# A change to a kernel

A Trainium2 kernel in raw Bass. Each change is traced through the code before it is run; then its result is given, and at the end why.

## The inputs

From the reference program:

~~~python
kernel_name = 'mk_recurrent_d2_jaxref_r8_cf61c7'
~~~

The reference program's inputs, by name, type and shape:

~~~text
L0_attn_x: float32 [1, 1024, 512]
L0_attn_Wqk_w: float32 [128, 512]
L0_attn_Wqk_b: float32 [128]
L0_attn_Wv_w: float32 [64, 512]
L0_attn_Wv_b: float32 [64]
L0_attn_Wo_w: float32 [512, 64]
L0_attn_Wo_b: float32 [512]
L0_ffn_W_base: float32 [512, 512]
L0_ffn_b_base: float32 [512]
L0_ffn_W_router: float32 [8, 512]
L0_ffn_A: float32 [8, 16, 512]
L0_ffn_B: float32 [8, 512, 16]
L1_attn_Wq: float32 [4096, 512]
L1_attn_Wk: float32 [1024, 512]
L1_attn_Wv: float32 [1024, 512]
L1_attn_Wo: float32 [512, 4096]
L1_attn_q_norm_w: float32 [128]
L1_attn_k_norm_w: float32 [128]
L1_ffn_w_up_codes: int32 [704512]
L1_ffn_w_up_absmax: float32 [11008]
L1_ffn_b_up: float32 [1376]
L1_ffn_w_up_lora_a: float32 [512, 16]
L1_ffn_w_up_lora_b: float32 [16, 1376]
L1_ffn_w_down_codes: int32 [704512]
L1_ffn_w_down_absmax: float32 [11008]
L1_ffn_b_down: float32 [512]
L1_ffn_w_down_lora_a: float32 [1376, 16]
L1_ffn_w_down_lora_b: float32 [16, 512]
~~~

## The kernel

This version passes the check below. Parts that the changes do not touch are left out, as marked.

~~~python
import math
import numpy as np
import concourse.bass as bass
from concourse import mybir
from contextlib import ExitStack
F32 = mybir.dt.float32
F32R = mybir.dt.float32r
I32 = mybir.dt.int32
ALU = mybir.AluOpType
ACT = mybir.ActivationFunctionType
AX = mybir.AxisListType
P = 128
TOK, D = 1024, 512
NT, KT = TOK // P, D // P
H0, E0 = 8, 8
NEXP, RANK0 = 8, 16
HKV, GRP, HD = 8, 4, 128
FF, RANK1 = 1376, 16
FT = -(-FF // P)
# ... lines 20 to 28 left out
UNITS, HEADS = 4, 4
NBX = UNITS * NT
W_H, W_L = 0, 5120
WOUT = KT * 768
QT = 10240
KTR = 12288
VN = 14336
PT = 16384
# ... lines 37 to 48 left out
C_BUP = C_QKW + 2
C_SLOPE = C_BUP + FT
C_ISL = C_SLOPE + HKV * GRP
C_EXP = C_ISL + HKV * 5
NCONST = C_EXP + 9
# ... lines 54 to 72 left out
DELTA_AT = {0: (3,), 1: (4,), 2: (5,), 3: (6,), 4: (7,), 5: (8,), 6: (9, 10)}
QK_FIRST = ((0, 0), (2, 0), (2, 1))
QK_THEN = ((1, 0), (3, 0), (3, 1), (0, 1), (1, 1))
T_A = {}
for _x in ([("QK",) + x for x in QK_FIRST] + [("VAR", t) for t in range(NT)] + [("QK",) + x for x in QK_THEN]):
# ... lines 78 to 84 stand in the diff
    FILL += [("B", _t, 0), ("B", _t, 1), ("X", _t), ("B", _t, 2), ("B", _t, 3), ("HN", _t)]
FILL_X = 24
PAIRS = 16
PAIRS_PRE = 2
def pair(n):
# ... lines 90 to 93 left out
HIGH_AT = {22: ("K", 0, 0), 23: ("K", 0, 1), 26: ("Q", 0, 0), 27: ("Q", 0, 1), 29: ("Q", 0, 2), 30: ("Q", 0, 3)}
LOW_AT = {24: ("K", 0, 0), 25: ("K", 0, 1), 27: ("Q", 0, 0), 28: ("Q", 0, 1), 30: ("Q", 0, 2), 31: ("Q", 0, 3)}
def token_items(s, first, last):
    return [(kind, s - d) for d, kind in enumerate(("OS", "OH", "WO", "LS", "LA", "XT")) if first <= s - d < last]
def head_items(s):
    return token_items(s, 0, EARLY) if s >= 0 else []
def unit_items(x):
# ... lines 101 to 103 left out
    seq = [("ST", 0)] + maxima[0]
# ... lines 105 to 109 left out
M_AT = {("SH", 0): 0}
# ... lines 111 to 113 left out
        M_AT[_i] = _k
# ... lines 115 to 119 left out
STEPS = NT * HKV
# ... lines 121 to 123 left out
def block_of(n):
    return ORDER[n % NT]
def slot_items(n):
    j = n % NT
    nk = block_of(n) + 1
    s1, s2, kv = n + 1 < STEPS, n + 2 < STEPS, n + NT < STEPS
    seq = []
# ... lines 131 to 167 left out
    else:
# ... lines 169 to 186 left out
        put("WO")
# ... lines 188 to 191 left out
        weights("Q", 2, 3)
        keys(5, 6, 7)
    put("QK", when=s2)
    ffn(STEPS - 2, ("FH", 0))
    ffn(STEPS - 1, ("FH", 1), "UP")
    put("E", "DB")
    ffn(STEPS - 2, ("FL", 0))
# ... lines 199 to 223 stand in the diff
S_BASE = S_PRO + 4
W_BASE = len(W_AT)
PV_BASE = UNITS * NT
OT_BASE = 0
EX_PRO = 0
EX_BASE = EX_PRO + 4
C_PRO = {("K", 0, 0): 0, ("K", 0, 1): 1, ("Q", 0, 0): 2, ("Q", 0, 1): 3, ("Q", 0, 2): 4, ("Q", 0, 3): 5,
         ("K", 1, 0): 6, ("K", 1, 1): 7}
def _tables():
    t, s, w, pv = T_BASE, S_BASE, W_BASE, PV_BASE
    c = len(C_PRO)
    sq = 8
    at = {}
# ... lines 237 to 268 left out
AT, T_LAST, S_END, W_END, PV_END, NCHUNK = _tables()
# ... lines 270 to 278 left out
def at(g, i, name):
    if isinstance(g, int):
        return AT[LOOP * g + i, name]
    step = AT[LOOP + i, name] - AT[i, name] if i >= 0 else AT[2 * LOOP + i, name] - AT[LOOP + i, name]
    return g * step + AT[i, name]
# ... lines 284 to 289 left out
def hold(eng, sem, value, passed):
    eng.wait_ge(sem, value)
    if not isinstance(value, int):
        eng.sem_inc(passed, 1)
class Tally:
    def __init__(self, eng, sem, passed):
        self.eng, self.sem, self.passed, self.base, self.n = eng, sem, passed, 0, 0
    def done(self, ins):
        ins.then_inc(self.sem, 1)
        self.n += 1
    def settle(self):
        hold(self.eng, self.sem, self.base + self.n, self.passed)
    def link(self, ins):
        self.done(ins)
        self.settle()
# ... lines 305 to 307 left out
def program(nc, x, w0, w1, codes, absmax, lora, consts, rows, rel, out):
    with ExitStack() as ctx:
        def sb(name, shape, dt=F32):
            return ctx.enter_context(nc.sbuf_tensor(name, shape, dt))
        def sem(name):
            return ctx.enter_context(nc.semaphore(name))
        x1_dram = nc.dram_tensor("x1_scratch", (TOK, D), F32, kind="Internal").ap()
        wd_dram = nc.dram_tensor("dequantised", (P, FT * 1024), F32, kind="Internal").ap()
        XT = sb("XT", [P, 2, KT, TOK], F32R)
# ... lines 317 to 322 left out
        REL = sb("REL", [P, TOK])
        RAW = sb("RAW", [P, 2, RAWC])
        QN = sb("QN", [P, 5 * HD])
        VS = sb("VS", [P, 4, HD])
        DQ = sb("DQ", [P, 4, DQN])
        C = sb("C", [P, NCONST])
        JUNK = sb("JUNK", [P, 10, HD], mybir.dt.bfloat16)
        NM = sb("NM", [P, 8])
        SM = sb("SM", [P, 8])
        RI = sb("RI", [P, 8])
        SQ = sb("SQ", [P, 2, 5])
        SQB = sb("SQB", [P, 2, 5])
        SQC = sb("SQC", [P, 2, 5])
        INV = sb("INV", [P, 2, 5])
        SLC = sb("SLC", [P, 4])
        QKW = sb("QKW", [P, 2])
        ST = sb("ST", [P, 2, 6])
# ... lines 340 to 345 stand in the diff
        MS = sb("MS", [P, 5])
        BQ = sb("BQ", [P, 4])
        RS = sb("RS", [P, 2, 8])
        ON = sb("ON", [P, 2, P])
        LA = DQ[:, :, :].rearrange("p a n -> p (a n)")
        HN = LA[:, 0:1024]
        ROWS = LA[:, 1536:1536 + NROWS]
# ... lines 353 to 355 left out
        XS = [PBF[:, t * D:(t + 1) * D] for t in range(4)]
        XN = [PBF[:, (4 + t) * D:(5 + t) * D] for t in range(4)]
        TMP = [PBF[:, (8 + t) * D:(9 + t) * D] for t in range(4)]
        PT0 = [PBF[:, k * HEADS * D:(k + 1) * HEADS * D] for k in range(2)]
        VF = K2F[:, 0:2048].rearrange("p (b h e) -> p b h e", b=NT, h=H0)
        X1 = [REL[:, 0:D], REL[:, D:2 * D], QN[:, 0:D], VS[:, :, :].rearrange("p a n -> p (a n)")] + XS
        X1N = [TMP[2], TMP[3], TMP[2], TMP[3]] + XN
        KN = [QN[:, 4 * HD:5 * HD]] + [K2F[:, 3072 + k * P:3200 + k * P] for k in range(3)]
# ... lines 364 to 370 left out
        S = [ctx.enter_context(nc.psum_tensor(f"S{k}", [P, 1024], F32)) for k in range(2)]
        T = [ctx.enter_context(nc.psum_tensor(f"T{k}", [P, 512], F32)) for k in range(2)]
        VB = ctx.enter_context(nc.psum_tensor("VB", [P, 512], F32))
        WB = ctx.enter_context(nc.psum_tensor("WB", [P, 512], F32))
# ... lines 375 to 386 left out
        t_full = sem("t_full")
        t_act = sem("t_act")
        t_free = sem("t_free")
        m_full = sem("m_full")
        m_free = sem("m_free")
        s_full = sem("s_full")
        s_free = sem("s_free")
        w_full = sem("w_full")
        w_free = sem("w_free")
        pv_done = sem("pv_done")
# ... lines 397 to 408 left out
        st_exp = sem("st_exp")
        sums_ready = sem("sums_ready")
        on_ready = sem("on_ready")
        vf_clear = sem("vf_clear")
        exp_done = sem("exp_done")
        probs_ready = sem("probs_ready")
        w_high = sem("w_high")
        split = sem("split")
# ... lines 417 to 423 stand in the diff
        var_ready = sem("var_ready")
        rstd_ready = sem("rstd_ready")
# ... lines 426 to 431 stand in the diff
        row_exp = sem("row_exp")
        y_ready = sem("y_ready")
        y_tanh = sem("y_tanh")
        gate_done = sem("gate_done")
# ... lines 436 to 459 left out
        def kv(group, off, n):
            return R[:, KTR + off:KTR + off + n] if group % 2 == 0 else K2[:, off:off + n]
        def kvf(group, off, n):
            return kv(group, off, n).bitcast(F32)
        def w1_view(kind, k, base):
            a, n = w1_place(kind, k)
            if kind != "K":
                return r(base + a, n)
            return r(base + k * 1536, 1536).rearrange("p (k n) -> p k n", k=2)[:, :, 512:768]
        def raw_view(kind, q):
            v = RAW[:, q % 2, 0:512]
            return v.rearrange("p (k n) -> p k n", k=2) if kind == "K" else v
        def y_psum(u):
            if u in (4, 5):
# ... lines 474 to 479 stand in the diff
            return tile((FW_HI, FW_LO)[half][j])[:, kt * P:(kt + 1) * P]
        def down_weights(half, j):
            return tile((FW_HI, FW_LO)[half][j])[:, 512:1024]
        def delta_bank(j, down):
            return VB if down and j >= 2 else WB
        def r(off, n, p=P):
            return R[0:p, off:off + n]
# ... lines 487 to 489 left out
        def _(sp):
            sp.dma_start(C[:, :], consts).then_inc(in_const, 16)
# ... lines 492 to 502 left out
            for t in range(4, NT):
                sp.wait_ge(xn_ready, t - 3)
# ... lines 505 to 637 left out
            row = (FT - 1) * 1024 + 512
# ... lines 639 to 654 left out
                sp.wait_ge(out_y[tt], 32)
        @block.gpsimd
        def _(pool):
            e = nc.gpsimd
            ch = Tally(pool, p_chain, p_passed)
# ... lines 660 to 670 stand in the diff
                ch.link(e.tensor_tensor(RI[:, k:k + 1], SM[:, k:k + 1], C[:, C_EXP + 5:C_EXP + 6], ALU.pow))
                e.tensor_scalar(pb(m, a, 0, L), pb(m, a, 0, L), RI[:, k:k + 1], scale,
                                ALU.mult, ALU.mult).then_inc(probs_ready, 1)
            def inverse_rms(g, m, count, n):
                k = m % 2
                hold(pool, squares, count, p_passed)
                ch.link(e.tensor_scalar(SQB[:, k, 0:n], SQ[:, k, 0:n], 1.0 / HD, RMS_EPS, ALU.mult, ALU.add))
                ch.link(e.tensor_tensor(SQC[:, k, 0:n], SQB[:, k, 0:n], C[:, C_EXP:C_EXP + n], ALU.pow))
                e.tensor_tensor(INV[:, k, 0:n], SQC[:, k, 0:n], C[:, bass.ds(g * 5 + C_ISL, n)], ALU.mult)\
                    .then_inc(inv_ready, 1)
            def inverse_k(b):
                hold(pool, squares0, b + 1, p_passed)
                ch.link(e.tensor_scalar(SQK[:, 1, b:b + 1], SQK[:, 0, b:b + 1], 1.0 / HD, RMS_EPS, ALU.mult, ALU.add))
                e.tensor_tensor(SQK[:, 2, b:b + 1], SQK[:, 1, b:b + 1], C[:, C_EXP:C_EXP + 1], ALU.pow)\
                    .then_inc(k0_inv, 1)
# ... lines 686 to 690 left out
            e.memset(C[FF % P:P, C_BUP + FT - 1:C_BUP + FT], 1.0).then_inc(pad_set, 1)
# ... lines 692 to 695 left out
            for q in range(W0_VAR):
                src, hi, lo, n = L0_CHUNKS[q]
                low_half(q, hi, lo, n)
                rstd(3 + q)
            for q in range(W0_VAR, NL0):
                src, hi, lo, n = L0_CHUNKS[q]
# ... lines 702 to 714 left out
            for t in range(NT):
                hn = HN[:, t * P:(t + 1) * P].rearrange("p (n r) -> p n r", r=RANK0)
                weight = RT[:, 7, t * NEXP:(t + 1) * NEXP].unsqueeze(2).to_broadcast([P, NEXP, RANK0])
                e.tensor_tensor(hn, hn, weight, ALU.mult).then_inc(hn_ready, 1)
            def shift0(u):
# ... lines 720 to 722 left out
                hi = r(PT, 16)
                ch.link(e.tensor_copy(hi, MX[:, :]))
                hi = hi.bitcast(F32).rearrange("p (b h) -> p b h", b=4)
# ... lines 726 to 728 left out
            def add_bias0(t):
                hold(pool, w_free, W_AT["F", t] + 1, p_passed)
                g = G[:, t * D:(t + 1) * D]
                e.tensor_tensor(g, g, ROWS[:, R_BB:R_BB + D], ALU.add).then_inc(y_ready, 1)
            def gate0(t):
# ... lines 734 to 736 left out
                e.tensor_tensor(g, g, TMP[t % 2], ALU.add).then_inc(gate_done, 1)
            def w1_low(kind, group, k):
# ... lines 739 to 741 left out
                e.tensor_tensor(w1_view(kind, k, W_L), raw_view(kind, q), w1_view(kind, k, W_H).bitcast(F32),
                                ALU.subtract).then_inc(split, 1)
            def add_x(t):
                hold(pool, w_free, W_AT["WO", t] + 1, p_passed)
                hold(pool, in_x[t % 4], 16 * (t // 4 + 3), p_passed)
                e.tensor_tensor(X1[t], X1[t], G[:, t * D:(t + 1) * D], ALU.add).then_inc(x1_ready, 1)
            pool.wait_ge(in_rows, 16)
            for x in range(NBX):
# ... lines 750 to 753 left out
                for it in unit_items(x):
                    if it[0] == "MM" and it[2] == PAIRS - 1:
                        shift0(it[1])
                    elif it[0] == "HN":
                        add_bias0(it[1])
                        if it[1]:
                            gate0(it[1] - 1)
                    elif it[0] == "WO":
# ... lines 762 to 777 stand in the diff
                divide(0, a, P, EX_PRO + a + 1, 1.0)
            def slot(g, i):
                n0 = g * LOOP + i
                known = LOOP * g + i if isinstance(g, int) else i
                L = block_of(i + 1) * P + P
                for it in slot_items(known):
                    if it == "V":
                        b, group = (i - 1) % NT, (i - 1) // NT + 1
                        hold(pool, t_act, at(g, i - 1, "PKV") + 1, p_passed)
                        hold(pool, pv_done, g * 72 + (PV_BASE + (i - 1) // NT * 36), p_passed)
# ... lines 788 to 815 left out
            def add_x1(u):
# ... lines 817 to 820 left out
                e.tensor_tensor(xx, xx, G[:, u * D:(u + 1) * D], ALU.add).then_inc(out_done, 1)
# ... lines 822 to 826 left out
        def _(act):
            e = nc.scalar
            act.wait_ge(in_const, 16)
            def high_xt(k, t):
                act.wait_ge(t_full, k + 1)
                e.activation(XT[:, 0, :, t * P:(t + 1) * P], T[k % 2][:, :].rearrange("p (k n) -> p k n", k=KT),
                             ACT.Copy).then_inc(t_act, 1)
# ... lines 834 to 840 left out
            def qk_halves(i, blk, bank):
                if i >= 2:
                    act.wait_ge(t_free, T_A[("QK",) + (QK_FIRST + QK_THEN)[i - 2]] + 1)
                e.activation(TMP[2 + i % 2], bank[:, :], ACT.Identity, bias=BQ[:, blk:blk + 1],
                             scale=MS[:, 2:3] if blk < 2 else MS[:, 4:5]).then_inc(qk_part, 1)
# ... lines 846 to 868 left out
            def exp0(x, p):
# ... lines 870 to 872 left out
                e.activation(PT0[x % 2][:, p * 1024:(p + 1) * 1024], S[p][:, :], ACT.Exp).then_inc(st_exp, 1)
            def high_hn(t):
                k = M_AT["X", t]
                act.wait_ge(m_full, k + 1)
                if t >= 2:
                    act.wait_ge(w_full, W_AT["F", t - 2] + 1)
                e.activation(r(OT + t % 2 * 256, P), T[k % 2][:, 0:P], ACT.Copy).then_inc(m_high, 1)
            def tanh0(t):
# ... lines 881 to 883 left out
                e.activation(TMP[t % 2], G[:, t * D:(t + 1) * D], ACT.Tanh, scale=0.5).then_inc(y_tanh, 1)
            def sums0(u):
                act.wait_ge(pv_done, (u + 1) * NT)
                if u == 3:
                    act.wait_ge(m_full, M_AT["X", NT - 1] + 1)
                e.activation(SUMS[u], VB[:, :], ACT.Copy).then_inc(sums_ready, 1)
            def w1_high(kind, group, k):
                q = QL1 + C_PRO[kind, group, k]
                act.wait_ge(in_raw[q % 2], 16 * (q // 2 + 1))
                e.activation(w1_view(kind, k, W_H), raw_view(kind, q), ACT.Copy).then_inc(w_high, 1)
            def high_on(t, k, full, high):
                act.wait_ge(full, k + 1)
                if t >= 2:
                    act.wait_ge(w_full, W_AT["WO", t - 2] + 1)
                e.activation(r(PT + 1024 + t % 2 * 256, P), T[k % 2][:, 0:P], ACT.Copy).then_inc(high, 1)
            for x in range(NBX):
                for it in unit_items(x):
# ... lines 901 to 904 left out
                    elif it[0] == "HN":
                        t = it[1]
                        act.wait_ge(w_full, W_AT["F", t] + 1)
                        e.activation(G[:, t * D:(t + 1) * D], WB[:, :], ACT.Copy).then_inc(w_free, 1)
                    elif it[0] == "B" and it[2] == 2:
                        tanh0(it[1] - 1)
                    elif it[0] == "OH":
                        high_on(it[1], M_AT[it], m_full, m_high)
                    elif it[0] == "XT":
                        k, t = M_AT[it], it[1]
                        act.wait_ge(m_full, k + 1)
                        e.activation(XT[:, 0, :, t * P:(t + 1) * P], T[k % 2][:, :].rearrange("p (k n) -> p k n", k=KT),
                                     ACT.Copy).then_inc(m_high, 1)
                if x in HIGH_AT:
                    w1_high(*HIGH_AT[x])
                if x and x % NT == 0:
                    sums0(x // NT - 1)
# ... lines 922 to 933 stand in the diff
                e.activation(VS[:, (m - 2) % 4, :], tk[:, HD:2 * HD], ACT.Copy).then_inc(t_act, 1)
            def high_q(m, tq, bq):
                act.wait_ge(t_full, tq)
                e.activation(r(QT + m % 2 * 1024, 512), bq[:, :], ACT.Copy, scale=QKW[:, 0:1]).then_inc(t_act, 1)
            def high_k(group, b, tk, bk):
                act.wait_ge(t_full, tk)
                e.activation(kv(group, b * P, P), bk[:, 0:P], ACT.Copy, scale=QKW[:, 1:2]).then_inc(t_act, 1)
            def exp1(m, a, L, count):
                act.wait_ge(s_free, count)
# ... lines 943 to 976 stand in the diff
                for ln in todo.get((jj, part), ()):
                    chunk = g * 4 + i // 4
                    to = {0: 1, 4: 2}.get(ln, 3)
                    if ln == 0:
                        act.wait_ge(in_codes, (chunk + 1) * 16)
                        act.wait_ge(out_dq, chunk * 16 + 16)
                    if ln > 1 and to == 3:
                        act.wait_ge(line_used, chunk * 6 + {2: 1, 3: 2, 5: 3, 6: 4, 7: 5}[ln])
                    if ln == 1:
                        act.wait_ge(dq_scaled, chunk + 1)
                    sc, bi = LINES[ln]
                    e.activation(DQ[:, to, :], CODES, ACT.Copy, scale=sc, bias=bi).then_inc(line, 1)
            def slot(g, i):
                known = LOOP * g + i if isinstance(g, int) else i
                n0 = g * LOOP + i
                L = block_of(i + 1) * P + P
                for it in slot_items(known):
                    if it[0] == "T":
                        kb = it[1]
                        c = at(g, i, ("PV", kb))
                        act.wait_ge(t_full, at(g, i, it) + 1)
                        act.wait_ge(pv_done, c - 2)
                        e.activation(r(PT + AT[i, ("PV", kb)] % 3 * 1024, 512), T[AT[known, it] % 2][:, :],
                                     ACT.Copy).then_inc(t_act, 1)
# ... lines 1001 to 1007 stand in the diff
                    elif it == "PKV":
                        if known == 0:
                            act.wait_ge(out_x1[3], 16)
                        squares_k(i + 2, at(g, i, "PKV") + 1, T[AT[known, "PKV"] % 2])
                    elif it == "QK":
                        high_q(i + 2, at(g, i, "QT") + 1, T[AT[known, "QT"] % 2])
                        if (known, "KT") in AT:
                            high_k(i // NT + 1, i % NT, at(g, i, "KT") + 1, T[AT[known, "KT"] % 2])
                    elif it == "E":
                        act.wait_ge(pv_done, at(g, i, ("PV", block_of(i))) + 1)
                        e.activation(r(OT + i % 2 * 1024, 512), VB[:, :], ACT.Copy).then_inc(ot_high, 1)
                    elif it[0] == "CH":
# ... lines 1020 to 1024 left out
                        elif c == 0:
                            act.wait_ge(t_full, at(g, i - 1, "WO") + 1)
                        act.wait_ge(in_raw[(QL1 + AT[known, it]) % 2], raw_count(g, i, it))
                        e.activation(w1_view(kind, c, W_H), raw_view(kind, QL1 + AT[known, it]), ACT.Copy).then_inc(w_high, 1)
                    elif it[0] == "FA":
# ... lines 1030 to 1032 left out
                        e.activation(r(dst, n, STACK), T[AT[known, it] % 2][0:STACK, 0:n], ACT.Copy).then_inc(t_act, 1)
                    elif it == "FB":
                        act.wait_ge(in_lora, 16 * 12)
                        e.activation(r(BU, FT * P, STACK), RAWF[0:STACK, 0:FT * P], ACT.Copy).then_inc(stack_high, 1)
                        e.activation(r(BD, D, STACK), VSF[0:STACK, :], ACT.Copy).then_inc(stack_high, 1)
# ... lines 1038 to 1045 left out
            def high_tile(j):
                act.wait_ge(delta_added, 2 * max(j, FT - 1 if j == FT - 2 else 0) + 2)
                e.activation(tile(FW_HI[j]), STAGE[j % 4], ACT.Copy).then_inc(fw_high, 1)
            def relu(u):
                k, j = up_at(u), u % FT
                act.wait_ge(t_full, k + 1)
                if u >= 2:
                    act.wait_ge(t_free, up_at(u - 2) + 1)
                if u == FT - 1:
                    act.wait_ge(pad_set, 1)
                e.activation(PBF[:, 2048 + u % 2 * 512:2560 + u % 2 * 512], T[k % 2][:, :], ACT.Relu,
                             bias=C[:, C_BUP + j:C_BUP + j + 1]).then_inc(t_act, 1)
# ... lines 1058 to 1078 left out
        def _(dve):
# ... lines 1080 to 1204 left out
            hi = r(PT + 1024, 16)
            ch.link(e.tensor_copy(hi, MX[:, :]))
            hi = hi.bitcast(F32).rearrange("p (b h) -> p b h", b=4)
# ... lines 1208 to 1252 left out
            def gated_output(t):
                dve.wait_ge(gate_done, t + 1)
                dve.wait_ge(w_full, W_AT["WO", t] + 1)
                g = G[:, t * D:(t + 1) * D]
                e.scalar_tensor_tensor(g, WB[:, :], 0.5, g, ALU.mult, ALU.mult).then_inc(w_free, 1)
            def stats_x1(t):
                dve.wait_ge(x1_ready, t + 1)
                if t >= 2:
                    dve.wait_ge(xn_ready, NT + t - 1)
                stats(NT + t, X1[t])
            def apply_x1(t):
                if t in (2, 3):
                    dve.wait_ge(m_full, M_AT["XT", t - 2] + 1)
                elif t == 4:
                    dve.wait_ge(pv_done, PV_BASE)
                apply(NT + t, X1[t], X1N[t])
# ... lines 1269 to 1271 left out
            for x in range(NBX):
                for it in unit_items(x):
# ... lines 1274 to 1281 left out
                    elif it[0] == "OS":
                        if it[1] == 0:
                            dve.wait_ge(bo_high, 1)
                            e.tensor_tensor(R[32:64, PT + 2048:PT + 2560], ROWS[32:64, R_BO:R_BO + D],
                                            R[32:64, PT + 2048:PT + 2560].bitcast(F32), ALU.subtract).then_inc(bo_low, 1)
# ... lines 1287 to 1292 left out
                    elif it[0] == "LS":
                        stats_x1(it[1])
                    elif it[0] == "LA":
                        apply_x1(it[1])
                    elif it[0] == "XT":
                        k, t = M_AT[it], it[1]
                        dve.wait_ge(m_high, H_AT[it] + 1)
                        e.tensor_tensor(XT[:, 1, :, t * P:(t + 1) * P], T[k % 2][:, :].rearrange("p (k n) -> p k n", k=KT),
                                        XT[:, 0, :, t * P:(t + 1) * P].bitcast(F32), ALU.subtract).then_inc(m_free, 1)
            def copy_k(tcount, tk, tprev):
# ... lines 1303 to 1315 stand in the diff
                        .then_inc(qk_ready, 1)
            def low_q(m, tq, bq):
                o = QT + m % 2 * 1024
                dve.wait_ge(t_act, tq)
                e.scalar_tensor_tensor(r(o + 512, 512), bq[:, :], QKW[:, 0:1], rf(o, 512), ALU.mult, ALU.subtract)\
                    .then_inc(t_free, 1)
            def low_k(group, b, tk, bk):
                dve.wait_ge(t_act, tk)
                e.scalar_tensor_tensor(kv(group, TOK + b * P, P), bk[:, 0:P], QKW[:, 1:2], kvf(group, b * P, P),
                                       ALU.mult, ALU.subtract).then_inc(t_free, 1)
            def bias_max(m, a, L, scount, bank):
                hold(dve, s_full, scount, v_passed)
                k = m % 2 * 4 + a
                e.tensor_tensor_reduce(out=pb(m, a, 0, L), in0=bank[:, 0:L], in1=REL[:, TOK - L:TOK],
                                       scale=SLC[:, a:a + 1], scalar=3.0e38, op0=ALU.add, op1=ALU.min,
                                       accum_out=NM[:, k:k + 1]).then_inc(s_free, 1)
            def low_pt(k, c, bank, kc):
# ... lines 1333 to 1355 stand in the diff
                if kind == "OS":
                    dve.wait_ge(t_act, T_AT[x] + 1)
                    normalise(t, T_AT[x], t_full, t_free)
                elif kind == "OH":
                    dve.wait_ge(t_act, T_AT[x] + 1)
                    low_on(t, T_AT[x], t_free)
                elif kind == "WO":
# ... lines 1363 to 1374 stand in the diff
                    low_k(0, t, T_AT[x] + 1, T[T_AT[x] % 2])
                elif kind == "SQ":
                    if t == 0:
                        dve.wait_ge(out_x1[2], 16)
                    scale_q0(t)
                elif kind == "QT":
                    low_q(t, T_AT[x] + 1, T[T_AT[x] % 2])
                elif kind == "S0":
                    for k in range(4):
                        dve.wait_ge(out_x1[k], 32)
# ... lines 1385 to 1391 stand in the diff
                chunk = g * 4 + i // 4
                if jj == 0 and part == 0 and not (isinstance(g, int) and LOOP * g + i == 0):
                    dve.wait_ge(in_absmax, chunk * 16)
                    e.tensor_tensor(DQ[:, 1, :], DQ[:, 1, :], DQ[:, 3, :], ALU.mult).then_inc(dq_scaled, 1)
                todo = {(1, 0): (1,), (1, 1): (2,), (2, 0): (3,), (2, 1): (5,), (3, 0): (6,), (3, 1): (7,)}
                for ln in todo.get((jj, part), ()):
                    dve.wait_ge(line, chunk * 8 + ln + 1)
                    b, op = (1, ALU.min) if ln < 4 else (2, ALU.max)
                    if ln not in (1, 5):
                        dve.wait_ge(line_used, chunk * 6 + {2: 1, 3: 2, 6: 4, 7: 5}[ln])
                    e.tensor_tensor(DQ[:, b, :], DQ[:, b, :], DQ[:, 3, :], op).then_inc(line_used, 1)
                if (jj, part) == (3, 1):
# ... lines 1404 to 1406 left out
                    dve.wait_ge(dq_selected, chunk + 1)
            def slot(g, i):
                known = LOOP * g + i if isinstance(g, int) else i
                n0 = g * LOOP + i
                L = block_of(i + 1) * P + P
                for it in slot_items(known):
# ... lines 1413 to 1423 left out
                    elif it == "WO":
                        dve.wait_ge(t_full, at(g, i, "WO") + 1)
                        t = block_of(i - 1)
                        dve.wait_ge(t_free, at(g, i, "WO"))
                        y, part = G[:, t * D:(t + 1) * D], T[AT[known, "WO"] % 2][:, :]
                        if known <= NT:
                            e.tensor_copy(y, part).then_inc(t_free, 1)
                        else:
                            e.tensor_tensor(y, y, part, ALU.add).then_inc(t_free, 1)
# ... lines 1433 to 1435 left out
                    elif it == "QN":
                        if known + NT < STEPS:
                            scale_qk(i + 2, n0 + 3, at(g, i, "PKV") + 1)
                        else:
                            dve.wait_ge(t_full, at(g, i - 1, "QT") + 1)
# ... lines 1441 to 1527 left out
        def _(pe):
            e = nc.tensor
            def mm3(dst, lh, ll, rh, rl, start, stop):
                e.matmul(dst, lh, rh, start=start, stop=False)
                e.matmul(dst, lh, rl, start=False, stop=False)
                return e.matmul(dst, ll, rh, start=False, stop=stop)
            def xt(half, kt, a, n):
                return XT[:, half, kt, a:a + n]
            def ring(k):
                if isinstance(k, int) and k < 2:
                    return
                pe.wait_ge(t_free, k - 1)
# ... lines 1540 to 1675 left out
            def turn_on(t, k, full):
                pe.wait_ge(on_ready, t + 1)
                e.transpose(T[k % 2][:, 0:P], ON[:, t % 2, :], IDENT).then_inc(full, 1)
            def output0(t, low, count):
                pe.wait_ge(w_free, W_AT["WO", t])
# ... lines 1681 to 1685 left out
                pe.wait_ge(low, count)
                o = PT + 1024 + t % 2 * 256 + P
                e.matmul(WB[:, :], r(o, P), r(WO0_H, D), start=False, stop=False)
                e.matmul(WB[:, :], r(o, P), r(WO0_L, D), start=False, stop=True).then_inc(w_full, 1)
# ... lines 1690 to 1692 left out
            for x in range(NBX):
                for it in unit_items(x):
# ... lines 1695 to 1711 left out
                    elif it[0] == "OH":
                        mring(M_AT[it])
                        pe.wait_ge(m_free, M_AT["OS", it[1]] + 1)
                        turn_on(it[1], M_AT[it], m_full)
                    elif it[0] == "WO":
                        output0(it[1], m_free, M_AT["OH", it[1]] + 1)
                    elif it[0] == "XT":
                        mring(M_AT[it])
                        turn_x(M_AT[it], X1N[it[1]], NT + it[1] + 1, m_full)
            values0(NBX - 1)
            def ring0(k):
                if k >= T_OUT + 2:
# ... lines 1724 to 1745 stand in the diff
                    last = e.transpose(bank[:, a * P:(a + 1) * P], QN[:, a * HD:(a + 1) * HD], IDENT)
                last.then_inc(t_full, 1)
            def transpose_k(k, bank, src):
                ring(k)
                e.transpose(bank[:, 0:P], src, IDENT).then_inc(t_full, 1)
            def scores1(m, a, L, wait_s, wait_t, bank):
                if a == 0:
                    pe.wait_ge(t_free, wait_t)
                if wait_s is not None:
                    pe.wait_ge(s_free, wait_s)
                q = QT + m % 2 * 1024 + a * P
                for c in range(0, L, 512):
                    w = min(512, L - c)
                    last = mm3(bank[:, c:c + w], r(q, P), r(q + 512, P), kv(m // NT, c, w), kv(m // NT, TOK + c, w),
                               True, True)
# ... lines 1761 to 1776 stand in the diff
                    if kind == "OS":
                        turn_sums(b, k, t_full)
                    elif kind == "OH":
                        pe.wait_ge(t_free, T_AT["OS", b] + 1)
# ... lines 1781 to 1796 stand in the diff
                pe.wait_ge(t_free, at(g, i, ("T", kb)) + 1)
                if kb == 0:
                    if not (isinstance(g, int) and LOOP * g + i == 0):
                        pe.wait_ge(ot_low, g * LOOP + i + OT_BASE)
                    if i % NT < 2:
                        pe.wait_ge(v_split, g * LOOP + i // NT * NT + (1 if i % NT == 0 else NT))
                o = PT + AT[i, ("PV", kb)] % 3 * 1024
                v = 2 * TOK + kb * P
                mm3(VB[:, :], kv(i // NT, v, P), kv(i // NT, v + TOK, P), r(o, 512), r(o + 512, 512),
                    kb == 0, kb == block_of(i)).then_inc(pv_done, 1)
            def output1(g, i, count_ot, k, bank):
# ... lines 1808 to 1816 left out
            def slot(g, i):
                known = LOOP * g + i if isinstance(g, int) else i
                L = block_of(i + 1) * P + P
                started = False
                for it in slot_items(known):
# ... lines 1822 to 1829 left out
                    elif it[0] == "T":
# ... lines 1831 to 1836 left out
                        bank = T[AT[known, it] % 2]
# ... lines 1838 to 1933 left out
def kernel(**inputs):
# ... lines 1935 to 1942 left out
    stacked, bias = [], []
# ... lines 1944 to 2004 left out
~~~

## The check

Each version is built for the chip and then run in the instruction-level simulator with its race detector on. The run must end, and the outputs must be finite and agree with the reference within bounds. A version can fail by a data race, a semaphore race, a deadlock, NaN or inf, wrong values, a read of memory that it has not written, or a refusal by the build. The simulator fills memory that was never written with NaN and refuses most reads of bytes that still belong to an earlier tile.

## Change 1, to the kernel above

~~~diff
--- before.py
+++ after.py
@@ -78,7 +78,8 @@
     T_A[_x] = NT + len(T_A)
 EARLY = 4
 W_AT = {}
-for _x in ([("F", t) for t in range(NT)] + [("WO", t) for t in range(EARLY)] + [("PQ", 0)] + [("WO", t) for t in range(EARLY, NT)] + [("PQ", 1)]):
+for _x in ([("F", t) for t in range(NT)] + [("WO", t) for t in range(EARLY)]
+           + [("WO", t) for t in range(EARLY, NT)] + [("PQ", 1)]):
     W_AT[_x] = len(W_AT)
 FILL = [("X", 0), ("HN", 0)]
 for _t in range(1, NT):
@@ -199,25 +200,22 @@
     ffn(STEPS - 1, ("FL", 1))
     return seq
 T_LN0, T_OUT = 0, 24
-KV_STEP = (0, 0, 1, 2, 6, 7, 8, 10)
-SC_STEP = (1, 1, 2, 3, 7, 8, 9, 11)
-KT_STEP = (2, 3, 4, 5, 8, 9, 10, 11)
-TAIL_STEPS = 12
-def tail_items(k):
-    seq = [("XT", EARLY - 1), ("KV", 0), ("PQ", 0)] if k == 0 else []
-    seq += token_items(EARLY + k, EARLY, NT)
-    if k == 9:
-        seq.append(("PQ", 1))
-    seq += [("SC", b) for b in range(NT) if SC_STEP[b] == k]
-    if k == 11:
-        seq.append(("SQ", 1))
-    seq += [("KT", b) for b in range(NT) if KT_STEP[b] == k]
-    seq += [("KV", b) for b in range(1, NT) if KV_STEP[b] == k]
-    return seq + {1: [("SQ", 0)], 2: [("QT", 0)], 11: [("S0", 0), ("QT", 1)]}.get(k, [])
-TAIL = [x for k in range(TAIL_STEPS) for x in tail_items(k)]
+TAIL = [("XT", EARLY - 1), ("KV", 0), ("OS", 4), ("KV", 1), ("VL", 0), ("OH", 4), ("OS", 5), ("KV", 2), ("VL", 1), ("WO", 4),
+        ("OH", 5), ("OS", 6), ("KV", 3), ("SC", 0), ("LS", 4), ("WO", 5), ("OH", 6), ("OS", 7), ("VL", 2),
+        ("SC", 1), ("KT", 0), ("LA", 4), ("LS", 5), ("WO", 6), ("OH", 7), ("SC", 2), ("KT", 1), ("XT", 4),
+        ("LA", 5), ("LS", 6), ("WO", 7), ("PQ", 0), ("VL", 3), ("SC", 3), ("KT", 2), ("XT", 5), ("LA", 6),
+        ("LS", 7), ("KV", 4), ("KT", 3), ("XT", 6), ("VL", 4), ("SQ", 0), ("LA", 7), ("KV", 5), ("SC", 4),
+        ("QT", 0), ("XT", 7), ("VL", 5), ("KT", 4), ("KV", 6), ("SC", 5), ("PQ", 1), ("KT", 5), ("KV", 7),
+        ("VL", 6), ("SC", 6), ("KT", 6), ("S0", 0), ("VL", 7), ("SC", 7), ("KT", 7), ("SQ", 1), ("QT", 1)]
+KV_FREE = {}
+for _x in TAIL:
+    if _x[0] in ("VL", "SC"):
+        KV_FREE[_x] = len(KV_FREE)
+def kv_bank(b):
+    return b % 2, b % 4 // 2 * 512
 T_AT = {}
 for _x in TAIL:
-    if _x[0] in ("OS", "OH", "XT", "KT", "KV", "QT"):
+    if _x[0] in ("OS", "OH", "XT", "KT", "QT"):
         T_AT[_x] = T_OUT + len(T_AT)
 T_BASE = T_OUT + len(T_AT)
 S_PRO = 16
@@ -340,6 +338,7 @@
         MV = sb("MV", [P, 2, 2])
         VE = sb("VE", [P, 2])
         RSTD = sb("RSTD", [P, 2])
+        NB = sb("NB", [P, 2])
         SQK = sb("SQK", [P, 3, 8])
         MX = sb("MX", [P, 16])
         MH = sb("MH", [P, 2, 2, 16])
@@ -417,7 +416,6 @@
         v_split = sem("v_split")
         squares0 = sem("squares0")
         k0_inv = sem("k0_inv")
-        k0_ready = sem("k0_ready")
         squares = sem("squares")
         inv_ready = sem("inv_ready")
         qk_ready = sem("qk_ready")
@@ -426,6 +424,11 @@
         xn_ready = sem("xn_ready")
         ones_set = sem("ones_set")
         bo_high = sem("bo_high")
+        kv_full = sem("kv_full")
+        kv_high = sem("kv_high")
+        kv_free = sem("kv_free")
+        q0_full = sem("q0_full")
+        q0_free = sem("q0_free")
         bo_low = sem("bo_low")
         x1_ready = sem("x1_ready")
         row_ready = sem("row_ready")
@@ -474,6 +477,9 @@
                 return (VB, WB)[u - 4][:, :]
             a = u % 4 if u < 4 else u - 6
             return S[a // 2][:, a % 2 * D:(a % 2 + 1) * D]
+        def kv_psum(b, lo, hi):
+            k, o = kv_bank(b)
+            return S[k][:, o + lo:o + hi]
         def tile(block):
             return R[:, block * 1024:(block + 1) * 1024] if block < 21 else K2[:, (block - 21) * 1024:(block - 20) * 1024]
         def up_weights(half, j, kt):
@@ -660,11 +666,16 @@
             def low_half(q, hi, lo, n, np_=P):
                 hold(pool, w_high, q + 1, p_passed)
                 e.tensor_tensor(r(lo, n, np_), RAW[0:np_, q % 2, 0:n], rf(hi, n, np_), ALU.subtract).then_inc(split, 1)
-            def rstd(t):
+            def rstd(t, bias=False):
                 k = t % 2
                 hold(pool, var_ready, t + 1, p_passed)
                 ch.link(e.tensor_scalar(VE[:, k:k + 1], MV[:, k, 1:2], 1.0, LN_EPS, ALU.mult, ALU.add))
-                e.tensor_tensor(RSTD[:, k:k + 1], VE[:, k:k + 1], C[:, C_EXP:C_EXP + 1], ALU.pow).then_inc(rstd_ready, 1)
+                root = e.tensor_tensor(RSTD[:, k:k + 1], VE[:, k:k + 1], C[:, C_EXP:C_EXP + 1], ALU.pow)
+                if bias:
+                    ch.link(root)
+                    ch.link(e.tensor_tensor(NB[:, k:k + 1], MV[:, k, 0:1], RSTD[:, k:k + 1], ALU.mult))
+                    root = e.tensor_scalar(NB[:, k:k + 1], NB[:, k:k + 1], -1.0, 0.0, ALU.mult, ALU.add)
+                root.then_inc(rstd_ready, 1)
             def divide(m, a, L, count, scale):
                 k = m % 2 * 4 + a
                 hold(pool, exp_done, count, p_passed)
@@ -762,16 +773,15 @@
                         add_x(it[1])
                     elif it[0] == "LS":
                         rstd(NT + it[1])
-            for k in range(TAIL_STEPS):
-                for kind, t in tail_items(k):
-                    if kind == "WO":
-                        add_x(t)
-                    elif kind == "LS":
-                        rstd(NT + t)
-                    elif kind == "KV":
-                        inverse_k(t)
-                    elif kind == "PQ":
-                        inverse_rms(0, t, 4 * t + 4, 4)
+            for kind, t in TAIL:
+                if kind == "WO":
+                    add_x(t)
+                elif kind == "LS":
+                    rstd(NT + t, True)
+                elif kind == "KV":
+                    inverse_k(t)
+                elif kind == "PQ":
+                    inverse_rms(0, t, 4 * t + 4, 4)
             w1_low("K", 1, 0)
             w1_low("K", 1, 1)
             for a in range(4):
@@ -922,12 +932,11 @@
                 if x == FILL_X:
                     tanh0(NT - 1)
             sums0(UNITS - 1)
-            def sum_squares(m, wcount, k):
-                act.wait_ge(w_full, wcount)
+            def sum_squares(m, full, count, bank):
+                act.wait_ge(full, count)
                 for a in range(4):
-                    e.activation(JUNK[:, m % 2 * 5 + a, :], WB[:, a * HD:(a + 1) * HD], ACT.Square,
+                    e.activation(JUNK[:, m % 2 * 5 + a, :], bank[:, a * HD:(a + 1) * HD], ACT.Square,
                                  accum_out=SQ[:, m % 2, a:a + 1]).then_inc(squares, 1)
-                return k
             def squares_k(m, tcount, tk):
                 act.wait_ge(t_full, tcount)
                 e.activation(JUNK[:, m % 2 * 5 + 4, :], tk[:, 0:HD], ACT.Square, accum_out=SQ[:, m % 2, 4:5]).then_inc(squares, 1)
@@ -943,34 +952,41 @@
                 k = m % 2 * 4 + a
                 e.activation(pb(m, a, 0, L), pb(m, a, 0, L), ACT.Exp, scale=-1.0, bias=NM[:, k:k + 1],
                              accum_out=SM[:, k:k + 1]).then_inc(exp_done, 1)
-            for s in range(TAIL_STEPS):
-                for x in tail_items(s):
-                    kind, b = x
-                    if kind == "OS":
-                        act.wait_ge(t_act, T_AT[x])
-                        act.sem_inc(t_act, 1)
-                    elif kind == "OH":
-                        high_on(b, T_AT[x], t_full, t_act)
-                    elif kind == "XT":
-                        high_xt(T_AT[x], b)
-                    elif kind == "PQ":
-                        sum_squares(b, W_AT[x] + 1, None)
-                    elif kind == "KV":
-                        k = T_AT[x]
-                        act.wait_ge(t_full, k + 1)
-                        e.activation(JUNK[:, b % 2 * 5 + 4, :], T[k % 2][:, 0:HD], ACT.Square,
-                                     accum_out=SQK[:, 0, b:b + 1]).then_inc(squares0, 1)
-                        e.activation(kv(0, 2 * TOK + b * P, P), T[k % 2][:, HD:2 * HD], ACT.Copy).then_inc(t_act, 1)
-                    elif kind == "KT":
-                        high_k(0, b, T_AT[x] + 1, T[T_AT[x] % 2])
-                    elif kind == "QT":
-                        high_q(b, T_AT[x] + 1, T[T_AT[x] % 2])
-                    elif kind == "S0":
-                        for a in range(4):
-                            exp1(0, a, P, a + 1)
-                    if x == ("KV", NT - 1):
+            def apply_act(t):
+                k = t % 2
+                act.wait_ge(rstd_ready, NT + t + 1)
+                act.wait_ge(x1_ready, t + 1)
+                if t == EARLY:
+                    act.wait_ge(pv_done, PV_BASE)
+                e.activation(X1N[t], X1[t], ACT.Identity, bias=NB[:, k:k + 1], scale=RSTD[:, k:k + 1]).then_inc(xn_ready, 1)
+            for x in TAIL:
+                kind, b = x
+                if kind == "OS":
+                    act.wait_ge(t_act, T_AT[x])
+                    act.sem_inc(t_act, 1)
+                elif kind == "OH":
+                    high_on(b, T_AT[x], t_full, t_act)
+                elif kind == "LA":
+                    apply_act(b)
+                elif kind == "XT":
+                    high_xt(T_AT[x], b)
+                elif kind == "PQ":
+                    sum_squares(b, (q0_full, w_full)[b], (1, W_AT["PQ", 1] + 1)[b], (VB, WB)[b])
+                elif kind == "KV":
+                    act.wait_ge(kv_full, b + 1)
+                    e.activation(JUNK[:, b % 2 * 5 + 4, :], kv_psum(b, 0, HD), ACT.Square, accum_out=SQK[:, 0, b:b + 1])\
+                        .then_inc(squares0, 1)
+                    e.activation(kv(0, 2 * TOK + b * P, P), kv_psum(b, HD, 2 * HD), ACT.Copy).then_inc(kv_high, 1)
+                    if b == NT - 1:
                         w1_high("K", 1, 0)
                         w1_high("K", 1, 1)
+                elif kind == "KT":
+                    high_k(0, b, T_AT[x] + 1, T[T_AT[x] % 2])
+                elif kind == "QT":
+                    high_q(b, T_AT[x] + 1, T[T_AT[x] % 2])
+                elif kind == "S0":
+                    for a in range(4):
+                        exp1(0, a, P, a + 1)
             def lines(g, i, part):
                 jj = i % 4
                 todo = {(1, 0): (0, 1), (1, 1): (2,), (2, 0): (3, 4), (2, 1): (5,), (3, 0): (6,), (3, 1): (7,)}
@@ -1001,7 +1017,7 @@
                     elif it[0] == "EX":
                         exp1(i + 1, it[1], L, at(g, i, ("S", it[1])) + (1 - S_PRO))
                     elif it == "PQ":
-                        sum_squares(i + 2, at(g, i, "PQ") + 1, None)
+                        sum_squares(i + 2, w_full, at(g, i, "PQ") + 1, WB)
                     elif it == "WO":
                         act.wait_ge(t_act, at(g, i, "WO"))
                         act.sem_inc(t_act, 1)
@@ -1303,13 +1319,13 @@
                 dve.wait_ge(t_act, tcount)
                 dve.wait_ge(t_full, tprev)
                 e.tensor_copy(QN[:, 4 * HD:5 * HD], tk[:, 0:HD]).then_inc(t_free, 1)
-            def scale_qk(m, icount, tcopy):
+            def scale_qk(m, icount, tcopy, bank=WB, free=w_free):
                 dve.wait_ge(inv_ready, icount)
                 k = m % 2
                 q = e.tensor_tensor(QN[:, 0:4 * HD].rearrange("p (a n) -> p a n", a=4),
-                                    WB[:, :].rearrange("p (a n) -> p a n", a=4),
+                                    bank[:, :].rearrange("p (a n) -> p a n", a=4),
                                     INV[:, k, 0:4].unsqueeze(2).to_broadcast([P, 4, HD]), ALU.mult)
-                q.then_inc(w_free, 1)
+                q.then_inc(free, 1)
                 if tcopy is not None:
                     dve.wait_ge(t_free, tcopy)
                     e.tensor_scalar(QN[:, 4 * HD:5 * HD], QN[:, 4 * HD:5 * HD], INV[:, k, 4:5], None, ALU.mult)\
@@ -1333,23 +1349,21 @@
                 dve.wait_ge(t_act, k)
                 o = PT + kc % 3 * 1024
                 e.tensor_tensor(r(o + 512, 512), bank[:, :], rf(o, 512), ALU.subtract).then_inc(t_free, 1)
-            def copies0(b):
-                k = T_AT["KV", b]
-                dve.wait_ge(t_act, k + 1)
+            def low_v0(b):
+                dve.wait_ge(kv_high, b + 1)
+                e.tensor_tensor(kv(0, 3 * TOK + b * P, P), kv_psum(b, HD, 2 * HD), kvf(0, 2 * TOK + b * P, P),
+                                ALU.subtract).then_inc(kv_free, 1)
+            def scale0(b):
+                dve.wait_ge(kv_high, b + 1)
+                dve.wait_ge(k0_inv, b + 1)
                 if b >= 4:
                     dve.wait_ge(t_full, T_AT["KT", b - 4] + 1)
-                ch.done(e.tensor_copy(KN[b % 4], T[k % 2][:, 0:HD]))
-                e.tensor_tensor(kv(0, 3 * TOK + b * P, P), T[k % 2][:, HD:2 * HD], kvf(0, 2 * TOK + b * P, P),
-                                ALU.subtract).then_inc(t_free, 1)
-            def scale0(b):
-                dve.wait_ge(k0_inv, b + 1)
-                ch.settle()
-                e.tensor_scalar(KN[b % 4], KN[b % 4], SQK[:, 2, b:b + 1], None, ALU.mult).then_inc(k0_ready, 1)
+                e.tensor_scalar(KN[b % 4], kv_psum(b, 0, HD), SQK[:, 2, b:b + 1], None, ALU.mult).then_inc(kv_free, 1)
             def scale_q0(m):
                 if m:
                     dve.wait_ge(t_full, T_AT["QT", m - 1] + 1)
-                scale_qk(m, m + 1, None)
-                dve.wait_ge(w_free, W_AT["PQ", m] + 1)
+                scale_qk(m, m + 1, None, (VB, WB)[m], (q0_free, w_free)[m])
+                dve.wait_ge(*((w_free, W_AT["PQ", 1] + 1) if m else (q0_free, 1)))
                 dve.sem_inc(qk_ready, 1)
             for x in TAIL:
                 kind, t = x
@@ -1363,12 +1377,10 @@
                     gated_output(t)
                 elif kind == "LS":
                     stats_x1(t)
-                elif kind == "LA":
-                    apply_x1(t)
                 elif kind == "XT":
                     low_xt(T_AT[x], t)
-                elif kind == "KV":
-                    copies0(t)
+                elif kind == "VL":
+                    low_v0(t)
                 elif kind == "SC":
                     scale0(t)
                 elif kind == "KT":
@@ -1385,7 +1397,7 @@
                     dve.wait_ge(out_dq, 16)
                     for a in range(4):
                         bias_max(0, a, P, S_PRO + a + 1, S[a % 2])
-            dve.wait_ge(t_free, T_BASE)
+            dve.wait_ge(kv_free, 2 * NT)
             dve.sem_inc(v_split, NT)
             def combine(g, i, part):
                 jj = i % 4
@@ -1724,22 +1736,24 @@
                     pe.wait_ge(t_free, k - 1)
                 else:
                     pe.wait_ge(m_free, M_END)
-            def project_q(row, wait_w, chunk):
-                pe.wait_ge(w_free, wait_w)
+            def project_q(row, wait_w, chunk, bank=WB, full=w_full):
+                if wait_w is not None:
+                    pe.wait_ge(w_free, wait_w)
                 for kt in range(KT):
                     pe.wait_ge(split, chunk(kt) + (QL1 + 1))
                     c = kt * 768
-                    last = mm3(WB[:, :], xt(0, kt, row * P, P), xt(1, kt, row * P, P), r(W_H + c, 512),
+                    last = mm3(bank[:, :], xt(0, kt, row * P, P), xt(1, kt, row * P, P), r(W_H + c, 512),
                                r(W_L + c, 512), kt == 0, kt == KT - 1)
-                last.then_inc(w_full, 1)
-            def project_kv(row, k, bank, chunk):
-                ring(k)
+                last.then_inc(full, 1)
+            def project_kv(row, k, bank, chunk, full=t_full):
+                if k is not None:
+                    ring(k)
                 pe.wait_ge(split, chunk + (QL1 + 1))
                 for kt in range(KT):
                     c = kt * 768 + 512
                     last = mm3(bank[:, 0:256], xt(0, kt, row * P, P), xt(1, kt, row * P, P), r(W_H + c, 256),
                                r(W_L + c, 256), kt == 0, kt == KT - 1)
-                last.then_inc(t_full, 1)
+                last.then_inc(full, 1)
             def transpose_q(k, bank):
                 ring(k)
                 for a in range(4):
@@ -1761,16 +1775,30 @@
                 last.then_inc(s_full, 1)
             for x in TAIL:
                 kind, b = x
-                if kind == "PQ":
+                if kind == "PQ" and b == 0:
+                    pe.wait_ge(sums_ready, UNITS)
+                    project_q(block_of(b), None, lambda kt: C_PRO["Q", 0, kt], VB, q0_full)
+                elif kind == "PQ":
+                    pe.wait_ge(t_free, T_AT["XT", block_of(b)] + 1)
                     project_q(block_of(b), W_AT[x], lambda kt: C_PRO["Q", 0, kt])
+                elif kind == "KV":
+                    if b < EARLY - 1:
+                        pe.wait_ge(m_free, M_AT["XT", b] + 1)
+                    else:
+                        pe.wait_ge(t_free, T_AT["XT", b] + 1)
+                    if b >= 4:
+                        pe.wait_ge(kv_free, max(KV_FREE["VL", b - 4], KV_FREE["SC", b - 4]) + 1)
+                    else:
+                        pe.wait_ge(st_exp, 2 * NBX)
+                    project_kv(b, None, kv_psum(b, 0, 2 * HD), C_PRO["K", 0, 1], kv_full)
                 elif kind == "WO":
                     output0(b, t_free, T_AT["OH", b] + 1)
                 elif kind == "S0":
                     for a in range(4):
                         if a < 2:
-                            pe.wait_ge(st_exp, 2 * NBX)
+                            pe.wait_ge(kv_free, max(KV_FREE["VL", 4 + a], KV_FREE["SC", 4 + a]) + 1)
                         scores1(0, a, P, a - 1 if a >= 2 else None, max(T_AT["KT", 0], T_AT["QT", 0]) + 1, S[a % 2])
-                elif kind in ("OS", "OH", "XT", "KV", "KT", "QT"):
+                elif kind in ("OS", "OH", "XT", "KT", "QT"):
                     k = T_AT[x]
                     if kind in ("OS", "OH", "XT") or k < T_OUT + 2:
                         ring0(k)
@@ -1781,16 +1809,12 @@
                         turn_on(b, k, t_full)
                     elif kind == "XT":
                         turn_x(k, X1N[b], NT + b + 1, t_full)
-                    elif kind == "KV":
-                        if b < EARLY - 1:
-                            pe.wait_ge(m_free, M_AT["XT", b] + 1)
-                        else:
-                            pe.wait_ge(t_free, T_AT["XT", b] + 1)
-                        project_kv(b, k, T[k % 2], C_PRO["K", 0, 1])
                     elif kind == "KT":
-                        pe.wait_ge(k0_ready, b + 1)
+                        pe.wait_ge(kv_free, KV_FREE["SC", b] + 1)
                         transpose_k(k, T[k % 2], KN[b % 4])
                     else:
+                        if b:
+                            pe.wait_ge(kv_free, 2 * NT)
                         pe.wait_ge(qk_ready, b + 1)
                         transpose_q(k, T[k % 2])
             def values1(g, i, kb):
~~~

### Trace

1. Hunks in order.
- `W_AT` drops `("PQ", 0)`, leaving 17 entries.
- `TAIL` becomes a hand-written list with the new kind `VL`, plus `KV_FREE` and `kv_bank`. `T_AT` loses `KV`.
- `NB` is new. `k0_ready` goes. `kv_full`, `kv_high`, `kv_free`, `q0_full` and `q0_free` arrive, with `kv_psum` over S0/S1.
- Pool: `rstd(..., True)` also writes `NB`, and the loop follows `TAIL`.
- ACT: `sum_squares` takes a bank, `apply_act` is new, and KV reads S.
- DVE: `low_v0` and `scale0` replace `copies0`, Q0 is read from VB, and the final fence is on `kv_free`.
- PE: PQ0 goes to VB and KV to S, with new waits for S0, KT and QT.

2. T numbering: XT3=24, OS4=25, OH4=26, OS5=27, OH5=28, OS6=29, OH6=30, OS7=31, KT0=32, OH7=33, KT1=34, XT4=35, KT2=36, XT5=37, KT3=38, XT6=39, QT0=40, XT7=41, KT4..KT7=42..45, QT1=46. `T_BASE` is 47 against 55 before, odd both times. ACT adds one `t_act` and DVE one `t_free` per entry. OS4 waits `t_act` 25, which XT3 brings. The ring is unbroken because KV left all three sides.

3. W numbering: F 0..7, WO 8..15, PQ1 16. PE waits `w_free` 16 for PQ1, ACT waits `w_full` 17, and DVE `scale_q0(1)` raises `w_free` to 17. PQ0 touches only `q0_*`. `W_BASE` = 17 agrees.

4. `KV_FREE`: VL0=0, VL1=1, SC0=2, VL2=3, SC1=4, SC2=5, VL3=6, SC3=7, VL4=8, VL5=9, SC4=10, SC5=11, VL6=12, SC6=13, VL7=14, SC7=15. Only DVE increments, in that order, and the strict FIFO of that queue keeps each count tied to its item. The total of 16 equals `2 * NT`.

5. S banks: b=0 S0 low, 1 S1 low, 2 S0 high, 3 S1 high, 4 S0 low again. KV4 waits `kv_free` 3 (VL0, SC0), KV5 5, KV6 6, KV7 8. The first four wait `st_exp, 2 * NBX`, the last layer-0 exponentials reading S. Do ACT and DVE meet in a bank? ACT squares, then copies with `kv_high`; both DVE readers wait `kv_high, b + 1`. The Trainium skill's PSUM page makes two engines in one bank and quadrant an error, and here every hand-over is by semaphore. Each 256-column group has its 2 KiB bank to itself, so `start` clears no neighbour.

6. S0 writes columns 0:128 of S0 and S1. Its waits are `kv_free` 11 and 12, covering KV4 and KV5. KV6 and KV7 sit in the high banks. Could wider later scores overwrite KV7? QT1, last in PE's tail, waits `kv_free` 16, so later PE work follows all reads.

7. VB for PQ0: `sums_ready, UNITS` means ACT finished the fourth read, and `values0(NBX - 1)` is earlier on PE. ACT squares after `q0_full`; DVE multiplies after `inv_ready` 1. Could the first loop PV overwrite Q0? QT0 on PE waits `qk_ready` 1, raised after `q0_free` 1.

8. Projection inputs. KV0..2 wait `m_free`, KV3..7 wait `t_free` of their XT. PQ0 has no XT wait of its own; its row is block 0, since S0 uses `L = P`, and KV0 earlier on PE took that wait. PQ1 indexes `T_AT["XT", block_of(1)]`, which exists only for blocks 3..7. `ORDER` is left out, but the old list put PQ1 at step 9, just after XT7 at step 8, and `v_split` demands `NT` for i=1. Both point to block 7; a block below 3 would fail as a missing key. XT7 precedes PQ1 in the new list.

9. LayerNorm. Pool writes VE (linked), RSTD (linked), NB = mean*rstd (linked), then NB = -NB with `rstd_ready`. RSTD has one increment on each path. ACT computes rstd*x + NB = (x-mean)*rstd. May `rstd(NT+6)` overwrite slot 0 while LA4 reads? `stats_x1(6)` waits `xn_ready` 13, which LA4 raises, and Pool waits `var_ready` from those stats. For t=4 and 5 the waits are 11 and 12, from the head applies. MV is shielded likewise.

10. `xn_ready` now has two incrementing engines. DVE gives 9..12 and ACT 13..16. Can 13 stand in for 12? PE's XT3 waits 12, and ACT's XT3 waits PE's `t_full` before LA4 is reached. Every increment of the first engine precedes the second's.

11. X1N[4..7] lie in PBF 2048:4096, where `PT0[1]` was. `apply_act(4)` keeps `pv_done, PV_BASE`. X1 is read after `x1_ready`. S0 later writes PBF from DVE; `low_xt` for XT7 depends through `t_act` and `t_full` on `xn_ready` 16, and so on LA7 and PE's read.

12. KN: `scale0(b)` reads PSUM directly, waits `k0_inv`, and for b>=4 waits for KT b-4 to be transposed. KT waits for the exact SC count. The removed `ch.done`/`settle` protected a copy that no longer exists. A PSUM source, SBUF pointer scalar and SBUF output are legal on VectorE; Pool touches no PSUM.

13. Deadlock: each engine follows one list, so every wait should name an earlier item. LS4 needs WO4; LA4 needs LS4; LS6 needs LA4; LS7 needs LA5; OH6 needs WO4 and OH7 needs WO5; SC4 needs KV4 and KT0; SC7 needs KT3; SQ0 needs PQ0; QT0 needs SQ0; S0 needs SC5 and QT0; SQ1 needs QT0 and PQ1; QT1 needs SC7. Pool reaches WO4 after KV0..KV2, whose squares ACT has by then. All point backwards. SP's waits are mostly left out.

14. Weights: `w1_high("K", 1, ...)` overwrites K columns after `kv_full` 8, when PE has read them for KV7; `w1_low` follows `w_high`.

15. Final fence: `kv_free` 16 before `v_split` covers every V low half. K halves are protected by `t_free` through KT and QT1, though the wait for m=1 scores is in left-out lines; KT7 still precedes QT1 in the list.

16. Weighing: no fault was found. The riskiest new access is KV in the score banks, closed by `pe.wait_ge(kv_free, max(...)+1)` and QT1's `kv_free, 2 * NT`. What remains is left-out code, such as `ORDER` or SP waits. The forecast is a pass.

Verdict before the run: it passes the check (chance of passing: 83 in 100).

### Result

The version passed the check. It also gave the right result on a Trainium2 chip.

## Why change 1 passed

A near version deadlocked:

~~~text
DeadlockException: Deadlock detected!
simulate(): machine quiescent with 11 timeline(s) still parked — deadlock:
  Core 0: PE is stuck at I-10529 (EventSemaphore, just before kernel.py:1765): k0_ready (Sem161) is 0 and must be >= 1. Nothing found on this core adds to it.
  Core 0: SP is stuck at I-121 (DMACopy, kernel.py:543): x1_ready (Sem176) is 6 and must be >= 7. PL I-677 (TensorTensor, kernel.py:759) would add 1, but comes 5 instructions after I-668, where PL is stuck; 1 more instruction would add to it.
[cut]
~~~

From that version to this one:

~~~diff
--- before.py
+++ after.py
@@ -417,5 +417,4 @@
         squares0 = sem("squares0")
         k0_inv = sem("k0_inv")
-        k0_ready = sem("k0_ready")
         squares = sem("squares")
         inv_ready = sem("inv_ready")
@@ -1812,5 +1811,5 @@
                         turn_x(k, X1N[b], NT + b + 1, t_full)
                     elif kind == "KT":
-                        pe.wait_ge(k0_ready, b + 1)
+                        pe.wait_ge(kv_free, KV_FREE["SC", b] + 1)
                         transpose_k(k, T[k % 2], KN[b % 4])
                     else:
~~~

The K-side hand-over from VectorE to PE was the easiest place to break. The removed `copies0`/`scale0` pair scaled K into `KN[b % 4]` and raised `k0_ready`. The new `scale0` reads `kv_psum(b, 0, HD)` and raises only `kv_free`. PE must therefore wait with `pe.wait_ge(kv_free, KV_FREE["SC", b] + 1)`. `KV_FREE` numbers `VL` and `SC` items in `TAIL` order, and VectorE alone increments `kv_free`, in that order, so `KT` 0 waits for 3: VL0, VL1, SC0.

The near version kept `pe.wait_ge(k0_ready, b + 1)`. Its message gives `k0_ready` as 0, needing at least 1, with nothing found that adds to it. That is the wait for `("KT", 0)`, certain on every schedule. SP's missing seventh `x1_ready` is likely a consequence: `("WO", 6)` stands after `("KT", 0)` in `TAIL`, so PE never issues it.

The same counter protects bank reuse. `("KV", 4)` waits for 3, and `("S0", 0)` waits for 10 and 12, after the reads of blocks 4 and 5. The rule, that a wait needs an increment some engine still performs, comes from the code and the message. The passing version also ran correctly on a chip; the near version on a chip is not run.

The trace in hindsight. Step 12 decided it: "KT waits for the exact SC count". That is the line the near version lacked, and step 13's backward-pointing order supports it.

Step 4 is false in "VL5=9, SC4=10": `TAIL` has `("SC", 4)` before `("VL", 5)`, so SC4=9 and VL5=10. Step 6 is false in "Its waits are `kv_free` 11 and 12": they are 10 and 12. The cover of blocks 4 and 5 still holds.

Step 8 inferred block 7 for PQ1 from left-out `ORDER`, and steps 13 and 15 leaned on unseen SP or loop lines. The pass settles that these raise no fault in the check; the chip run gave the right result.

To carry over. When a producer is rewritten to signal another semaphore, look up for every remaining wait on the old one who still increments it. When the new counter is shared by two kinds of item, recount each threshold from the order in which the producer issues them.
